# A change to a kernel

A Trainium2 kernel in raw Bass. Each change is traced through the code before it is run; then its result is given, and at the end why.

## The inputs

From the reference program:

~~~python
kernel_name = 'mk_rec_standalone_d1_rec_r8_2b2dd8'
_drawn_inputs = setup_inputs
def setup_inputs(seed: int=0):
    np.random.seed(seed)
    _w = jnp.asarray
    def _rec_inputs():
        import jax
        import jax.numpy as jnp
        _rk = jax.random.key(seed)
        r_features = jax.random.uniform(jax.random.fold_in(_rk, 1), (1024, 2, 5128), jnp.float32, 0.0, 1)
        r_stm = 0.00782532 + 1.00527 * jax.random.normal(jax.random.fold_in(_rk, 2), (1024, 2, 1), jnp.float32)
        return (r_features, r_stm)
    r_features, r_stm = _rec_inputs()
    def _L0_rec_setup():
        import jax, jax.numpy as jnp
        import numpy as np
        B, P, NUM_FEATURES, M = (512, 2, 5128, 512)
        key = jax.random.key(seed)
        ks = jax.random.split(key, 8)
        return {'features': jax.random.uniform(ks[0], (B, P, NUM_FEATURES), dtype=jnp.float32), 'stm': jax.random.normal(ks[1], (B, P, 1), dtype=jnp.float32), 'W_ft': jax.random.normal(ks[2], (M, NUM_FEATURES), dtype=jnp.float32) * 0.01, 'b_ft': jax.random.normal(ks[3], (M,), dtype=jnp.float32) * 0.01, 'W1': jax.random.normal(ks[4], (32, 2 * M), dtype=jnp.float32) * 0.05, 'b1': jax.random.normal(ks[5], (32,), dtype=jnp.float32) * 0.05, 'W2': jax.random.normal(ks[6], (1, 32), dtype=jnp.float32) * 0.1, 'b2': jax.random.normal(ks[7], (1,), dtype=jnp.float32) * 0.1}
    _L0_rec_all = _L0_rec_setup()
    _L0_rec_in = {k: v for k, v in _L0_rec_all.items() if k in ('W_ft', 'b_ft', 'W1', 'b1', 'W2', 'b2')}
    del _L0_rec_all
    return {'r_features': r_features, 'r_stm': r_stm, 'L0_rec_W_ft': _L0_rec_in['W_ft'], 'L0_rec_b_ft': _L0_rec_in['b_ft'], 'L0_rec_W1': _L0_rec_in['W1'], 'L0_rec_b1': _L0_rec_in['b1'], 'L0_rec_W2': _L0_rec_in['W2'], 'L0_rec_b2': _L0_rec_in['b2']}
def setup_inputs(seed=0):
    import zlib
    import numpy as np
    out = dict(_drawn_inputs(seed))
    spreads = {}
    factors = {'L0_rec_b_ft': 2.797}
    for name, (base, spread) in spreads.items():
        noise = np.random.default_rng([zlib.crc32(name.encode()), seed]).standard_normal(out[name].shape)
        drawn = base * np.exp(spread * noise) if base else spread * noise
        out[name] = jnp.asarray(drawn.astype(out[name].dtype))
    for name, factor in factors.items():
        out[name] = (out[name] * factor).astype(out[name].dtype)
    return out
~~~

## The kernel

This version passes the check below.

~~~python
from contextlib import ExitStack
import concourse.bass as bass
from concourse import mybir
F32 = mybir.dt.float32
F32R = mybir.dt.float32r
ALU = mybir.AluOpType
ACT = mybir.ActivationFunctionType
P = 128
BANK = 512
HALF = 256
WARM_UP = 22
K_PAIRS = 20
COLS = 1024
MH = 256
PASSES = 3
STEPS = PASSES * K_PAIRS + K_PAIRS // 2
STAGED = 4
OPEN = 12
RAW = 6
RAW_HOME = 4
HI = 3
OPEN_HALVES = ((0, 0), (1, 0), (2, 0), (0, 1), (3, 0), (1, 1), (2, 1), (3, 1)) + tuple(
    (g, pos) for g in range(STAGED, OPEN) for pos in range(2))
TURN = 2 * K_PAIRS
LATE_S2 = STAGED
CLOSING = ((0, 0, 0, BANK), (1, 1, 0, BANK), (2, 2, 0, BANK), (3, 3, 0, HALF), (3, 4, HALF, BANK))
HALVES = (((0, 0, 0), (1, 1, 4)), ((1, 1, 0), (0, 0, 4)), ((1, 0, 0), (0, 1, 4)), ((0, 0, 0), (1, 1, 0)))
def pass_of(g):
    f = min(g // K_PAIRS, PASSES)
    return f, g - f * K_PAIRS
def feature_net(nc, x_p, w_p, x_rest, w_rest, stm, b_ft, w1_t, b1, w2_t, b2, out):
    L1 = w1_t.shape[2]
    Q = P // L1
    QB = BANK // Q
    M = 2 * MH
    UT = M // P
    PERSP = COLS // BANK
    KT1 = PERSP * UT
    R = 8
    ctx = ExitStack()
    with ctx:
        base = (nc.sbuf_base + 63) // 64 * 64
        place = [base]
        def sb(name, shape, dt=F32, at=None):
            nbytes = 4
            for n in shape[1:]:
                nbytes *= n
            offset = place[0] if at is None else at
            if at is None:
                place[0] += (nbytes + 63) // 64 * 64
            return nc.alloc_sbuf_tensor_at(name, shape, dt, offset=offset)
        def sem(name):
            return ctx.enter_context(nc.semaphore(name))
        CST = 2 * RAW_HOME
        TST = CST + 4
        KEPT = 2 * RAW
        OUT = TST + 8
        xs_at = place[0]
        xs = sb("xs", [P, TST + K_PAIRS, COLS])
        x_lo = [sb("x_lo_home", [P, CST, COLS], F32R, at=xs_at),
                sb("x_lo_early", [P, 4, COLS], F32R, at=xs_at + 4 * CST * COLS),
                sb("x_lo_late", [P, 4, COLS], F32R, at=xs_at + 4 * TST * COLS)]
        ws_at = place[0]
        ws = sb("ws", [P, KEPT + K_PAIRS, MH])
        w_lo = sb("w_lo", [P, RAW, 2, MH], F32R, at=ws_at)
        x_hi = sb("x_hi", [P, HI, 2, COLS], F32R)
        w_hi = sb("w_hi", [P, HI, 2, MH], F32R)
        c_at = place[0]
        c_early = sb("c_early", [P, 2, 2 * COLS])
        c_late = sb("c_late", [P, 2, 2 * COLS], at=xs_at + 4 * CST * COLS)
        c_all = [c_early[:, 0, :], c_early[:, 1, :], c_late[:, 0, :], c_late[:, 1, :]]
        open_x = sb("open_x", [P, STAGED, COLS], at=c_at)
        xr_raw = sb("xr_raw", [P, 2, COLS], at=c_at)
        wr_raw = sb("wr_raw", [P, 2, MH], at=c_at + 8 * COLS)
        xr_low = sb("xr_low", [P, 2, COLS], F32R, at=c_at)
        wr_low = sb("wr_low", [P, 2, MH], F32R, at=c_at + 8 * COLS)
        xr_at = place[0]
        xr = sb("xr", [P, 2, COLS], F32R)
        open_w = sb("open_w", [P, STAGED, MH], at=xr_at)
        wr = sb("wr", [P, 2, MH], F32R)
        stm_at = xs_at + 4 * (TST + 4) * COLS
        stm_all = sb("stm_all", [P, 2, COLS], at=stm_at)
        hid = sb("hid", [P, 2, QB], at=stm_at + 8 * COLS)
        res = sb("res", [Q, 2, QB], at=stm_at + 9 * COLS)
        b_ft_col = sb("b_ft_col", [P, UT])
        w1_sb = sb("w1_sb", [P, KT1, L1])
        b1_col = sb("b1_col", [P, 1])
        zero = sb("zero", [P, QB])
        w2_diag = sb("w2_diag", [P, Q])
        b2_col = sb("b2_col", [Q, 1])
        idle = sb("idle", [P, BANK // 2], mybir.dt.bfloat16)
        sums = ctx.enter_context(nc.psum_tensor("sums", [P, 8, BANK], F32))
        x_loaded = [sem(f"x_loaded{j}") for j in range(RAW)]
        w_loaded = [sem(f"w_loaded{j}") for j in range(RAW)]
        t_loaded = [sem(f"t_loaded{j}") for j in range(RAW)]
        s_loaded = [sem(f"s_loaded{j}") for j in range(RAW)]
        open_w_loaded = [sem(f"open_w_loaded{j}") for j in range(STAGED)]
        open_x_loaded = [sem(f"open_x_loaded{j}") for j in range(STAGED + 1)]
        open_hi = sem("open_hi")
        open_lo = sem("open_lo")
        a_done = sem("a_done")
        x_sum = sem("x_sum")
        w_sum = sem("w_sum")
        s_kept = sem("s_kept")
        x_hi_ready = sem("x_hi_ready")
        w_hi_ready = sem("w_hi_ready")
        x_lo_ready = sem("x_lo_ready")
        w_lo_ready = sem("w_lo_ready")
        step_done = sem("step_done")
        bank_full = sem("bank_full")
        drained = sem("drained")
        seeded = sem("seeded")
        half_moved = sem("half_moved")
        idle_zeroed = sem("idle_zeroed")
        rest_loaded = sem("rest_loaded")
        rest_hi = sem("rest_hi")
        rest_low = sem("rest_low")
        rest_ready = sem("rest_ready")
        rest_full = sem("rest_full")
        const_zeroed = sem("const_zeroed")
        zero_built = sem("zero_built")
        b_loaded = sem("b_loaded")
        head_loaded = sem("head_loaded")
        stm_loaded = sem("stm_loaded")
        c_sum = sem("c_sum")
        act_ready = sem("act_ready")
        last_sum = sem("last_sum")
        l1_seeded = sem("l1_seeded")
        l1_summed = sem("l1_summed")
        hid_ready = sem("hid_ready")
        l2_full = sem("l2_full")
        res_ready = sem("res_ready")
        stored = sem("stored")
        REST_DMAS = P // (2 * R) + Q
        HEAD_DMAS = 1 + 3 * Q
        def slot(g):
            return g % RAW if g < TURN else (g - TURN) % RAW
        def raw_x(g):
            n = slot(g)
            if n < RAW_HOME:
                return 2 * n
            return (CST if g < TURN else TST) + 2 * (n - RAW_HOME)
        def raw_w(g):
            return 2 * slot(g)
        def x_pair(g):
            f, k = pass_of(g)
            i = raw_x(g)
            j = TST + k if f < 2 else i + 1
            return xs[:, i:j + 1:j - i, :]
        def low_x(g):
            n = slot(g)
            if n < RAW_HOME:
                return x_lo[0][:, 2 * n:2 * n + 2, :]
            n = 2 * (n - RAW_HOME)
            return x_lo[1 if g < TURN else 2][:, n:n + 2, :]
        def w_pair(g):
            f, k = pass_of(g)
            i = raw_w(g)
            j = KEPT + k if f == 1 else i + 1
            return ws[:, i:j + 1:j - i, :]
        def loads_x(g):
            f, _ = pass_of(g)
            return 0 if g < STAGED else 2 if f == PASSES else 1
        def loads_w(g):
            f, _ = pass_of(g)
            return 2 if f == PASSES else 1
        def x_count(g):
            return 16 * sum(loads_x(i) for i in range(g + 1) if slot(i) == slot(g))
        def w_count(g):
            return 16 * sum(loads_w(i) for i in range(g + 1) if slot(i) == slot(g))
        def t_count(k):
            return 16 * (k // RAW + 1)
        def later(g):
            return g - OPEN + 1
        def pieces(g, pos):
            if (g, pos) == (0, 0) or (g < STAGED and pos == 1):
                return (0, BANK), (BANK, COLS)
            return ((0, COLS),)
        def halves_before(n):
            return sum(1 + len(pieces(*half)) for half in OPEN_HALVES[:n])
        def x_sums(g):
            return g + 1 + min(g + 1, STAGED)
        def kept_count(g):
            f, k = pass_of(g)
            if f == 0:
                return max(g + 1 - LATE_S2, 0)
            return K_PAIRS - LATE_S2 + k + 1 if f == 1 and k < LATE_S2 else K_PAIRS
        block = ctx.enter_context(nc.Block())
        @block.sync
        def _(sp):
            sp.dma_start(open_x[:, 0, 0:BANK], x_p[0, :, 0, 0:BANK]).then_inc(open_x_loaded[0], 16)
            sp.dma_start(open_x[:, 0, BANK:COLS], x_p[0, :, 0, BANK:COLS]).then_inc(open_x_loaded[STAGED], 16)
            for g, pos in OPEN_HALVES[1:2 * STAGED]:
                if pos == 0:
                    if g > 1:
                        sp.dma_start(open_w[:, g, :], w_p[g, :, 0, :]).then_inc(open_w_loaded[g], 16)
                    sp.dma_start(open_x[:, g, :], x_p[g, :, 0, :]).then_inc(open_x_loaded[g], 16)
                else:
                    sp.dma_start(ws[:, raw_w(g) + 1, :], w_p[g, :, 1, :]).then_inc(w_loaded[g], 16)
                    sp.dma_start(ws[:, KEPT + g, :], w_p[g, :, 2, :]).then_inc(s_loaded[g], 16)
                    sp.dma_start(xs[:, TST + g, :], x_p[g, :, 1, :]).then_inc(t_loaded[g], 16)
            for g in range(STAGED, STEPS):
                f, k = pass_of(g)
                if g in (TURN + RAW_HOME, TURN + RAW_HOME + 1):
                    sp.wait_ge(x_sum, x_sums(TURN + 2 * (g - TURN - RAW_HOME) + 1))
                elif TURN <= g < TURN + RAW_HOME:
                    sp.wait_ge(step_done, g - RAW_HOME + 1)
                elif g >= RAW:
                    sp.wait_ge(step_done, g - RAW + 1)
                i, j, n = raw_w(g), raw_x(g), slot(g)
                if f == 0:
                    sp.dma_start(ws[:, i:i + 2, :], w_p[k, :, 0:2, :]).then_inc(w_loaded[n], 16)
                    sp.dma_start(ws[:, KEPT + k, :], w_p[k, :, 2, :]).then_inc(s_loaded[n], 16)
                    sp.dma_start(xs[:, j, :], x_p[k, :, 0, :]).then_inc(x_loaded[n], 16)
                    sp.dma_start(xs[:, TST + k, :], x_p[k, :, 1, :]).then_inc(t_loaded[n], 16)
                elif f == 1:
                    sp.dma_start(ws[:, i:i + 2, :], w_p[k, :, 0:2, :]).then_inc(w_loaded[n], 16)
                    sp.dma_start(xs[:, j:j + 2, :], x_p[k, :, 1:3, :]).then_inc(x_loaded[n], 16)
                elif f == 2:
                    sp.dma_start(ws[:, i:i + 2, :], w_p[k, :, 2:4, :]).then_inc(w_loaded[n], 16)
                    sp.dma_start(xs[:, j:j + 2, :], x_p[k, :, 2:4, :]).then_inc(x_loaded[n], 16)
                else:
                    for pos in range(2):
                        sp.dma_start(ws[:, i + pos, :], w_p[2 * k + pos, :, 3, :]).then_inc(w_loaded[n], 16)
                        sp.dma_start(xs[:, j + pos, :], x_p[2 * k + pos, :, 3, :]).then_inc(x_loaded[n], 16)
                if g == TURN + 10:
                    sp.wait_ge(x_sum, x_sums(TURN + 5))
                    sp.dma_start(stm_all[:, :, :].rearrange("p h n -> p (h n)"),
                                 stm.rearrange("(a n) -> a n", a=1).broadcast_to([P, 2 * COLS]))\
                        .then_inc(stm_loaded, 16)
            for n, h in enumerate((1, 0)):
                sp.wait_ge(res_ready, n + 1)
                sp.dma_start(out.rearrange("(h q n) -> h q n", h=2, q=Q)[h], res[:, h, :]).then_inc(stored, 16)
            sp.wait_ge(stored, 32)
        @block.gpsimd
        def _(pool):
            pool.memset(zero[:, :], 0.0).then_inc(zero_built, 1)
            pool.memset(w2_diag[:, :], 0.0).then_inc(const_zeroed, 1)
            pool.wait_ge(step_done, 9)
            pool.dma_start(b_ft_col[:, :], b_ft).then_inc(b_loaded, 16)
            pool.dma_start(xr_raw[:, :, :], x_rest).then_inc(rest_loaded, 16)
            pool.dma_start(wr_raw[:, :, :], w_rest).then_inc(rest_loaded, 16)
            pool.dma_start(w1_sb[:, :, :], w1_t).then_inc(head_loaded, 16)
            pool.wait_ge(const_zeroed, 1)
            for q in range(Q):
                pool.dma_start(b1_col[q * L1:(q + 1) * L1, :], b1).then_inc(head_loaded, 16)
                pool.dma_start(w2_diag[q * L1:(q + 1) * L1, q:q + 1], w2_t).then_inc(head_loaded, 16)
                pool.dma_start(b2_col[q:q + 1, :], b2).then_inc(head_loaded, 16)
            pool.wait_ge(rest_low, 1)
            for q in range(2 * R, P, 4 * R):
                pool.dma_start(wr[q:q + 2 * R, :, :].bitcast(F32), wr_low[q:q + 2 * R, :, :].bitcast(F32))\
                    .then_inc(rest_ready, 16)
            pool.wait_ge(rest_low, 2)
            for q in range(R, P, 2 * R):
                pool.dma_start(xr[q:q + R, :, :].bitcast(F32), xr_low[q:q + R, :, :].bitcast(F32))\
                    .then_inc(rest_ready, 16)
        @block.scalar
        def _(sc):
            def open_half(n, g, pos):
                if g >= HI:
                    sc.wait_ge(step_done if pos else a_done, g - HI + 1)
                if pos == 0 and g < STAGED:
                    sc.wait_ge(open_w_loaded[g], 16)
                    nc.scalar.activation(w_hi[:, g % HI, 0, :], open_w[:, g, :], ACT.Copy).then_inc(open_hi, 1)
                    sc.wait_ge(open_x_loaded[g], 16)
                    for i, (a, b) in enumerate(pieces(g, 0)):
                        if i:
                            sc.wait_ge(open_x_loaded[STAGED], 16)
                        nc.scalar.activation(x_hi[:, g % HI, 0, a:b], open_x[:, g, a:b], ACT.Copy).then_inc(open_hi, 1)
                elif pos == 0:
                    sc.wait_ge(w_loaded[slot(g)], w_count(g))
                    nc.scalar.activation(w_hi[:, g % HI, 0, :], ws[:, raw_w(g), :], ACT.Copy).then_inc(open_hi, 1)
                    sc.wait_ge(x_loaded[slot(g)], x_count(g))
                    nc.scalar.activation(x_hi[:, g % HI, 0, :], xs[:, raw_x(g), :], ACT.Copy).then_inc(open_hi, 1)
                else:
                    sc.wait_ge(w_sum, g + 1)
                    nc.scalar.activation(w_hi[:, g % HI, 1, :], ws[:, raw_w(g) + 1, :], ACT.Copy)\
                        .then_inc(open_hi, 1)
                    parts = pieces(g, 1)
                    for i, (a, b) in enumerate(parts):
                        sc.wait_ge(x_sum, x_sums(g) - len(parts) + i + 1)
                        nc.scalar.activation(x_hi[:, g % HI, 1, a:b], xs[:, TST + g, a:b], ACT.Copy)\
                            .then_inc(open_hi, 1)
            def round_step(g):
                f, k = pass_of(g)
                sc.wait_ge(step_done, g - HI + 1)
                if f < PASSES:
                    sc.wait_ge(w_sum, g + 1)
                    if f == 1 and k < LATE_S2:
                        sc.wait_ge(s_kept, kept_count(g))
                else:
                    sc.wait_ge(w_loaded[slot(g)], w_count(g))
                nc.scalar.activation(w_hi[:, g % HI, :, :], w_pair(g), ACT.Copy).then_inc(w_hi_ready, 1)
                if f < PASSES:
                    sc.wait_ge(x_sum, x_sums(g))
                else:
                    sc.wait_ge(x_loaded[slot(g)], x_count(g))
                nc.scalar.activation(x_hi[:, g % HI, :, :], x_pair(g), ACT.Copy).then_inc(x_hi_ready, 1)
            def seed(b):
                sc.wait_ge(drained, 16 + b + 1)
                nc.scalar.activation(sums[:, b, :], c_all[0][:, b * BANK:(b + 1) * BANK], ACT.Identity,
                                     bias=b_ft_col[:, b // 2:b // 2 + 1]).then_inc(seeded, 1)
            def seed_again(b):
                sc.wait_ge(c_sum, 4)
                sc.wait_ge(drained, 16 + b + 1)
                nc.scalar.activation(sums[:, b, :], c_all[3][:, (b - 4) * BANK:(b - 3) * BANK], ACT.Copy)\
                    .then_inc(seeded, 1)
            def drain(f, banks=range(8)):
                for b in banks:
                    if b < 7:
                        sc.wait_ge(bank_full, 7 * f + b + 1)
                    else:
                        sc.wait_ge(step_done, K_PAIRS * (f + 1))
                    half, n = divmod(b, 4)
                    src = sums[:, b, :]
                    cols = slice(n * BANK, (n + 1) * BANK)
                    if f == 0:
                        nc.scalar.activation(c_all[half][:, cols], src, ACT.Copy).then_inc(drained, 1)
                    elif f == 1:
                        bias = b_ft_col[:, 2 + n // 2:3 + n // 2]
                        if half == 0:
                            nc.scalar.activation(c_all[2][:, cols], src, ACT.Copy).then_inc(drained, 1)
                        else:
                            nc.scalar.activation(c_all[3][:, cols], src, ACT.Identity, bias=bias)\
                                .then_inc(drained, 1)
                    else:
                        m = 2 * half + n // 2
                        to = xs[:, OUT + 2 * half + n // 2, (n % 2) * BANK:(n % 2 + 1) * BANK]
                        nc.scalar.activation(to, src, ACT.Identity, bias=b_ft_col[:, m:m + 1])\
                            .then_inc(drained, 1)
                        if 2 <= b <= 3:
                            seed(b - 2)
                        if b == 3:
                            seed(2)
                            seed(3)
            for g in range(2):
                sc.dma_start(open_w[:, g, :], w_p[g, :, 0, :]).then_inc(open_w_loaded[g], 16)
            for n, (g, pos) in enumerate(OPEN_HALVES):
                open_half(n, g, pos)
            for g in range(OPEN, STEPS):
                if g == 14:
                    sc.wait_ge(rest_loaded, 16 * 2)
                    nc.scalar.activation(wr[:, :, :], wr_raw[:, :, :], ACT.Copy).then_inc(rest_hi, 1)
                if g == 15:
                    nc.scalar.activation(xr[:, :, :], xr_raw[:, :, :], ACT.Copy).then_inc(rest_hi, 1)
                if g == K_PAIRS + 2:
                    sc.wait_ge(rest_ready, 16 * REST_DMAS)
                    drain(0)
                if g == TURN + 2:
                    sc.wait_ge(b_loaded, 16)
                    drain(1)
                if g == 3 * K_PAIRS + 1:
                    drain(2, range(4))
                if g == 3 * K_PAIRS + 2:
                    drain(2, range(4, 8))
                if g == 3 * K_PAIRS + 5:
                    for b in range(4, 8):
                        seed_again(b)
                round_step(g)
            sc.wait_ge(head_loaded, 16 * HEAD_DMAS)
            sc.wait_ge(zero_built, 1)
            sc.wait_ge(c_sum, 14)
            for n in range(2):
                nc.scalar.activation(sums[:, 6 + n, 0:QB], zero[:, :], ACT.Identity,
                                     bias=b1_col[:, 0:1]).then_inc(l1_seeded, 1)
            sc.wait_ge(step_done, STEPS - 2)
            nc.scalar.activation(sums[:, 4, HALF:BANK], sums[:, 3, HALF:BANK], ACT.Copy).then_inc(half_moved, 1)
        @block.vector
        def _(dve):
            def open_low(n, g, pos):
                before = halves_before(n)
                if pos == 0 and g < STAGED:
                    w_src, x_src = open_w[:, g, :], open_x[:, g, :]
                elif pos == 0:
                    w_src, x_src = ws[:, raw_w(g), :], xs[:, raw_x(g), :]
                else:
                    w_src, x_src = ws[:, raw_w(g) + 1, :], xs[:, TST + g, :]
                dve.wait_ge(open_hi, before + 1)
                nc.vector.tensor_tensor(w_lo[:, slot(g), pos, :], w_src, w_hi[:, g % HI, pos, :].bitcast(F32),
                                        ALU.subtract).then_inc(open_lo, 1)
                for i, (a, b) in enumerate(pieces(g, pos)):
                    dve.wait_ge(open_hi, before + 2 + i)
                    nc.vector.tensor_tensor(low_x(g)[:, pos, a:b], x_src[:, a:b],
                                            x_hi[:, g % HI, pos, a:b].bitcast(F32), ALU.subtract)\
                        .then_inc(open_lo, 1)
            def sums_of(g):
                f, k = pass_of(g)
                i, j, n = raw_w(g), raw_x(g), slot(g)
                staged = g < STAGED
                dve.wait_ge(w_loaded[n], w_count(g))
                if f == 0:
                    if staged:
                        dve.wait_ge(open_w_loaded[g], 16)
                    dve.wait_ge(s_loaded[n], t_count(k))
                    nc.vector.tensor_tensor(ws[:, i + 1, :], ws[:, i + 1, :], ws[:, KEPT + k, :], ALU.add)\
                        .then_inc(w_sum, 1)
                    dve.wait_ge(t_loaded[n], t_count(k))
                    if staged:
                        dve.wait_ge(open_x_loaded[g], 16)
                        if g == 0:
                            dve.wait_ge(open_x_loaded[STAGED], 16)
                    else:
                        dve.wait_ge(x_loaded[n], x_count(g))
                    b11 = open_x[:, g, :] if staged else xs[:, j, :]
                    for a, b in pieces(g, 1):
                        nc.vector.tensor_tensor(xs[:, TST + k, a:b], xs[:, TST + k, a:b], b11[:, a:b],
                                                ALU.subtract).then_inc(x_sum, 1)
                    if k >= LATE_S2:
                        dve.wait_ge(w_sum, g + 1)
                        nc.vector.tensor_tensor(ws[:, KEPT + k, :], ws[:, i + 1, :], ws[:, i, :], ALU.subtract)\
                            .then_inc(s_kept, 1)
                elif f == 1:
                    nc.vector.tensor_tensor(ws[:, i, :], ws[:, i, :], ws[:, i + 1, :], ALU.subtract)\
                        .then_inc(w_sum, 1)
                    if k < LATE_S2:
                        dve.wait_ge(w_sum, g + 1)
                        nc.vector.tensor_tensor(ws[:, KEPT + k, :], ws[:, KEPT + k, :], ws[:, i, :], ALU.subtract)\
                            .then_inc(s_kept, 1)
                    dve.wait_ge(x_loaded[n], x_count(g))
                    nc.vector.tensor_tensor(x_pair(g), xs[:, j + 1:j + 2, :].broadcast_to([P, 2, COLS]),
                                            x_pair(g), ALU.subtract).then_inc(x_sum, 1)
                elif f == 2:
                    dve.wait_ge(s_kept, K_PAIRS)
                    nc.vector.tensor_tensor(ws[:, i + 1, :], ws[:, i + 1, :], ws[:, KEPT + k, :], ALU.subtract)\
                        .then_inc(w_sum, 1)
                    dve.wait_ge(x_loaded[n], x_count(g))
                    nc.vector.tensor_tensor(xs[:, j + 1, :], xs[:, j + 1, :], xs[:, TST + k, :], ALU.subtract)\
                        .then_inc(x_sum, 1)
            def low_step(g):
                dve.wait_ge(s_kept, kept_count(g))
                dve.wait_ge(w_hi_ready, later(g))
                nc.vector.tensor_tensor(w_lo[:, slot(g), :, :], w_pair(g),
                                        w_hi[:, g % HI, :, :].bitcast(F32), ALU.subtract).then_inc(w_lo_ready, 1)
                dve.wait_ge(x_hi_ready, later(g))
                nc.vector.tensor_tensor(low_x(g), x_pair(g),
                                        x_hi[:, g % HI, :, :].bitcast(F32), ALU.subtract).then_inc(x_lo_ready, 1)
            def combine(block_, m, other, after):
                cols = slice(m * COLS, (m + 1) * COLS)
                dve.wait_ge(drained, after)
                nc.vector.tensor_tensor(c_all[block_][:, cols], c_all[block_][:, cols], other, ALU.add)\
                    .then_inc(c_sum, 1)
            def scale(block_, h, m, src, summed):
                cols = slice(m * COLS, (m + 1) * COLS)
                dve.wait_ge(stm_loaded, 16)
                dve.wait_ge(c_sum, summed)
                nc.vector.tensor_tensor(c_all[block_][:, cols], src, stm_all[:, h, :], ALU.mult)\
                    .then_inc(c_sum, 1)
            def clip(block_, summed):
                dve.wait_ge(c_sum, summed)
                nc.vector.tensor_scalar(c_all[block_][:, :], c_all[block_][:, :], 0.0, 1.0, ALU.max, ALU.min)\
                    .then_inc(act_ready, 1)
            def hidden(n, h):
                dve.wait_ge(l1_summed, n + 1)
                nc.vector.tensor_scalar(hid[:, h, :], sums[:, 6 + n, 0:QB], 0.0, 1.0,
                                        ALU.max, ALU.min).then_inc(hid_ready, 1)
            def result(n, h):
                dve.wait_ge(head_loaded, 16 * HEAD_DMAS)
                dve.wait_ge(l2_full, n + 1)
                nc.vector.tensor_scalar(res[:, h, :], sums[0:Q, 4 + n, 0:QB],
                                        b2_col[:, 0:1], None, ALU.add).then_inc(res_ready, 1)
            nc.vector.memset(idle[:, :], 0.0).then_inc(idle_zeroed, 1)
            for n, (g, pos) in enumerate(OPEN_HALVES):
                if pos if g < STAGED else not pos:
                    sums_of(g)
                open_low(n, g, pos)
            sums_of(OPEN)
            fourth = PASSES * K_PAIRS
            for g in range(OPEN, STEPS):
                low_first = TURN - 1 <= g < TURN + 3
                if low_first:
                    low_step(g)
                if g + 1 < STEPS:
                    sums_of(g + 1)
                if not low_first:
                    low_step(g)
                if g == 14:
                    dve.wait_ge(rest_hi, 1)
                    nc.vector.tensor_tensor(wr_low[:, :, :], wr_raw[:, :, :], wr[:, :, :].bitcast(F32),
                                            ALU.subtract).then_inc(rest_low, 1)
                if g == 15:
                    dve.wait_ge(rest_hi, 2)
                    nc.vector.tensor_tensor(xr_low[:, :, :], xr_raw[:, :, :], xr[:, :, :].bitcast(F32),
                                            ALU.subtract).then_inc(rest_low, 1)
                for m in range(2):
                    cols = slice(m * COLS, (m + 1) * COLS)
                    if g == TURN + 5 + m:
                        combine(3, m, c_all[2][:, cols], 16)
                    if g == TURN + 8 + m:
                        dve.wait_ge(c_sum, m + 1)
                        combine(3, m, c_all[1][:, cols], 16)
                    if g == fourth:
                        combine(1, m, xs[:, OUT + m, :], 20)
                    if g == fourth + 1:
                        scale(1, 1, m, c_all[1][:, cols], m + 5)
                    if g == fourth + 3:
                        combine(2, m, xs[:, OUT + 2 + m, :], 24)
                    if g == fourth + 4:
                        scale(2, 0, m, c_all[2][:, cols], m + 9)
                if g == fourth + 2:
                    clip(1, 8)
                if g == fourth + 5:
                    clip(2, 12)
                    dve.wait_ge(rest_full, 1)
                    for m in range(2):
                        scale(3, 1, m, sums[:, 4 + 2 * m:6 + 2 * m, :].rearrange("p b n -> p (b n)"), 12)
                if g == fourth + 6:
                    clip(3, 14)
            hidden(0, 1)
            for n, (b, src, lo, hi) in enumerate(CLOSING):
                cols = slice(b * BANK + lo, b * BANK + hi)
                dve.wait_ge(bank_full, 7 * PASSES + n + 1)
                nc.vector.scalar_tensor_tensor(out=c_all[0][:, cols], in0=sums[:, src, lo:hi], scalar=1.0,
                                               in1=stm_all[:, 0, (b % 2) * BANK + lo:(b % 2) * BANK + hi],
                                               op0=ALU.mult, op1=ALU.mult).then_inc(last_sum, 1)
                dve.wait_ge(last_sum, n + 1)
                nc.vector.tensor_scalar(c_all[0][:, cols], c_all[0][:, cols], 0.0, 1.0, ALU.max, ALU.min)\
                    .then_inc(act_ready, 1)
            hidden(1, 0)
            result(0, 1)
            result(1, 0)
        @block.tensor
        def _(pe):
            def product(bank, w, x, m, c, start, stop=False):
                return nc.tensor.matmul(sums[:, bank, :], w[:, m * P:(m + 1) * P], x[:, c * BANK:(c + 1) * BANK],
                                        start=start, stop=stop, skip_group_check=True)
            def operands(g, wpos, xpos):
                return (w_hi[:, g % HI, wpos, :], w_lo[:, slot(g), wpos, :],
                        x_hi[:, g % HI, xpos, :], low_x(g)[:, xpos, :])
            def open_products(n, g, pos):
                before = halves_before(n)
                _, _, bank = HALVES[0][pos]
                wh, wl, xh, xl = operands(g, pos, pos)
                split = len(pieces(g, pos)) > 1
                groups = ((0,), (1,)) if split else ((0, 1),)
                for i, cs in enumerate(groups):
                    pe.wait_ge(open_hi, before + 2 + i)
                    for c in cs:
                        for m in range(2):
                            product(bank + m * 2 + c, wh, xh, m, c, g == 0)
                    pe.wait_ge(open_lo, before + 1)
                    for m in range(2):
                        for c in cs:
                            product(bank + m * 2 + c, wl, xh, m, c, False)
                    pe.wait_ge(open_lo, before + 2 + i)
                    for c in cs:
                        for m in range(2):
                            mm = product(bank + m * 2 + c, wh, xl, m, c, False)
                mm.then_inc(step_done if pos else a_done, 1)
            def step(g):
                f, k = pass_of(g)
                last = g == STEPS - 1 or (f < PASSES and k == K_PAIRS - 1)
                for n, (wpos, xpos, bank) in enumerate(HALVES[f]):
                    wh, wl, xh, xl = operands(g, wpos, xpos)
                    first = k == 0 and (n == 0 or f < PASSES)
                    start = first and (f == 0 or (f == 1 and bank == 4))
                    if n == 0:
                        pe.wait_ge(w_hi_ready, later(g))
                        pe.wait_ge(x_hi_ready, later(g))
                        if last:
                            pe.wait_ge(w_lo_ready, later(g))
                            pe.wait_ge(x_lo_ready, later(g))
                    for m in range(2):
                        for c in range(PERSP):
                            b = bank + m * 2 + c
                            if first:
                                if f < PASSES:
                                    pe.wait_ge(drained, 8 * (f - 1) + b + 1)
                                else:
                                    pe.wait_ge(seeded, b + 1)
                            product(b, wh, xh, m, c, start)
                            if last and f < PASSES:
                                product(b, wh, xl, m, c, False)
                                mm = product(b, wl, xh, m, c, False, stop=True)
                                if not (n == 1 and m == 1 and c == PERSP - 1):
                                    mm.then_inc(bank_full, 1)
                        if last and f < PASSES:
                            continue
                        if n == 0 and m == 0 and not last:
                            pe.wait_ge(w_lo_ready, later(g))
                            pe.wait_ge(x_lo_ready, later(g))
                        for c in range(PERSP):
                            product(bank + m * 2 + c, wh, xl, m, c, False)
                        for c in range(PERSP):
                            mm = product(bank + m * 2 + c, wl, xh, m, c, False)
                mm.then_inc(step_done, 1)
            def closing():
                pe.wait_ge(w_lo_ready, later(STEPS - 1))
                pe.wait_ge(x_lo_ready, later(STEPS - 1))
                for n, (b, dst, lo, hi) in enumerate(CLOSING):
                    m, c = divmod(b, PERSP)
                    if b == 3:
                        pe.wait_ge(half_moved, 1)
                    for g in (STEPS - 2, STEPS - 1):
                        for pos in range(2):
                            wh, wl, xh, xl = operands(g, pos, pos)
                            for w, x in ((wh, xh), (wh, xl), (wl, xh)):
                                mm = nc.tensor.matmul(sums[:, dst, lo:hi], w[:, m * P:(m + 1) * P],
                                                      x[:, c * BANK + lo:c * BANK + hi], start=False,
                                                      stop=g == STEPS - 1 and pos == 1, skip_group_check=True)
                    mm.then_inc(bank_full, 1)
                first_layer(1, 2, 3)
                for n, (b, _, lo, hi) in enumerate(CLOSING):
                    pe.wait_ge(act_ready, 3 + n + 1)
                    mm = first_layer(1, 0, b, lo // QB, hi // QB)
                mm.then_inc(l1_summed, 1)
                second_layer(0, 1)
                second_layer(1, 0)
            def rest_rows(bank, w_block, h):
                for m in range(2):
                    for c in range(PERSP):
                        q = 32 * (m * 2 + c)
                        mm = nc.tensor.matmul(sums[:, bank + m * 2 + c, :],
                                              wr[q:q + 32, w_block, m * P:(m + 1) * P],
                                              xr[q:q + 32, h, c * BANK:(c + 1) * BANK], start=False, stop=False,
                                              skip_group_check=True)
                return mm
            def first_layer(n, block_, b, q_from=0, q_to=Q):
                m, c = divmod(b, PERSP)
                k = c * UT + 2 * (block_ // 2) + m
                for q in range(q_from, q_to):
                    mm = nc.tensor.matmul(sums[q * L1:(q + 1) * L1, 6 + n, 0:QB], w1_sb[:, k, :],
                                          c_all[block_][:, b * BANK + q * QB:b * BANK + (q + 1) * QB],
                                          start=False, stop=b == 3 and block_ in (0, 3),
                                          skip_group_check=True)
                return mm
            def second_layer(n, h):
                pe.wait_ge(hid_ready, n + 1)
                nc.tensor.matmul(sums[0:Q, 4 + n, 0:QB], w2_diag[:, :], hid[:, h, :],
                                 start=True, stop=True).then_inc(l2_full, 1)
            pe.wait_ge(idle_zeroed, 1)
            for _ in range(WARM_UP):
                nc.tensor.matmul(sums[:, 7, 0:BANK // 2], idle[:, 0:P], idle[:, :], start=True, stop=True)
            for n, (g, pos) in enumerate(OPEN_HALVES):
                open_products(n, g, pos)
            for g in range(OPEN, STEPS - 2):
                step(g)
                if g == TURN + 9:
                    pe.wait_ge(rest_ready, 16 * REST_DMAS)
                    rest_rows(0, 0, 1)
                    rest_rows(4, 1, 0)
                if g == PASSES * K_PAIRS + 3:
                    pe.wait_ge(seeded, 8)
                    rest_rows(4, 1, 1).then_inc(rest_full, 1)
                    rest_rows(0, 0, 0)
            pe.wait_ge(head_loaded, 16 * HEAD_DMAS)
            pe.wait_ge(l1_seeded, 2)
            pe.wait_ge(act_ready, 3)
            for b in range(4):
                first_layer(0, 1, b)
            for b in range(4):
                mm = first_layer(0, 3, b)
            mm.then_inc(l1_summed, 1)
            for b in range(3):
                first_layer(1, 2, b)
            closing()
def kernel(**inputs):
    import numpy as np
    import concourse.bacc as bacc
    from concourse.bass_utils import run_bass_kernel_spmd
    arr = {k: np.asarray(v) for k, v in inputs.items()}
    x = arr["r_features"]
    w = arr["L0_rec_W_ft"]
    B, PERSP, F = x.shape
    half = B // 2
    full = 2 * K_PAIRS * P
    x_t = x.reshape(2, half, PERSP, F).transpose(3, 0, 2, 1).reshape(F, 2, PERSP * half)
    x_k = x_t[:full].reshape(K_PAIRS, 2, P, 2, COLS)
    x_p = np.stack([x_k[:, 0, :, 0], x_k[:, 0, :, 1], x_k[:, 1, :, 1], x_k[:, 1, :, 0]], axis=2)
    w_k = w.T[:full].reshape(K_PAIRS, 2, P, 2, MH)
    w_p = np.stack([w_k[:, 0, :, 0], w_k[:, 0, :, 1], w_k[:, 1, :, 1], w_k[:, 1, :, 0]], axis=2)
    rest = F - full
    x_rest = np.ascontiguousarray(np.tile(x_t[full:], (P // rest, 1, 1)))
    w_rest = np.ascontiguousarray(np.tile(w.T[full:].reshape(rest, 2, MH), (P // rest, 1, 1)))
    laid_out = {
        "x_p": np.ascontiguousarray(x_p),
        "w_p": np.ascontiguousarray(w_p),
        "x_rest": x_rest,
        "w_rest": w_rest,
        "stm": np.ascontiguousarray(
            arr["r_stm"].reshape(2, half, PERSP).transpose(0, 2, 1)).reshape(-1),
        "b_ft": np.ascontiguousarray(arr["L0_rec_b_ft"].reshape(-1, 128).T),
        "w1_t": np.ascontiguousarray(arr["L0_rec_W1"].T.reshape(-1, 128, 32).transpose(1, 0, 2)),
        "b1": arr["L0_rec_b1"].reshape(-1, 1),
        "w2_t": np.ascontiguousarray(arr["L0_rec_W2"].T),
        "b2": arr["L0_rec_b2"].reshape(1, 1),
    }
    nc = bacc.Bacc("TRN2", target_bir_lowering=False, num_devices=1, dynamic_dma_scratch_size=4096)
    args = [nc.dram_tensor(k, a.shape, mybir.dt.from_np(a.dtype), kind="ExternalInput").ap()
            for k, a in laid_out.items()]
    out = nc.dram_tensor("out", (B,), F32, kind="ExternalOutput").ap()
    feature_net(nc, *args, out)
    r = run_bass_kernel_spmd(nc, [laid_out], core_ids=[0])
    return r.results[0]["out"].reshape(B, 1)
~~~

## The check

Each version is built for the chip and then run in the instruction-level simulator with its race detector on. The run must end, and the outputs must be finite and agree with the reference within bounds. A version can fail by a data race, a semaphore race, a deadlock, NaN or inf, wrong values, a read of memory that it has not written, or a refusal by the build. The simulator fills memory that was never written with NaN and refuses most reads of bytes that still belong to an earlier tile.

## Change 1, to the kernel above

~~~diff
--- before.py
+++ after.py
@@ -32,6 +32,7 @@
     L1 = w1_t.shape[2]
     Q = P // L1
     QB = BANK // Q
+    QH = HALF // Q
     M = 2 * MH
     UT = M // P
     PERSP = COLS // BANK
@@ -230,7 +231,8 @@
                         .then_inc(stm_loaded, 16)
             for n, h in enumerate((1, 0)):
                 sp.wait_ge(res_ready, n + 1)
-                sp.dma_start(out.rearrange("(h q n) -> h q n", h=2, q=Q)[h], res[:, h, :]).then_inc(stored, 16)
+                sp.dma_start(out.rearrange("(h a q n) -> h q a n", h=2, a=2, q=Q)[h],
+                             res[:, h, :].rearrange("q (a n) -> q a n", a=2)).then_inc(stored, 16)
             sp.wait_ge(stored, 32)
         @block.gpsimd
         def _(pool):
@@ -449,13 +451,13 @@
                 dve.wait_ge(c_sum, summed)
                 nc.vector.tensor_scalar(c_all[block_][:, :], c_all[block_][:, :], 0.0, 1.0, ALU.max, ALU.min)\
                     .then_inc(act_ready, 1)
-            def hidden(n, h):
-                dve.wait_ge(l1_summed, n + 1)
-                nc.vector.tensor_scalar(hid[:, h, :], sums[:, 6 + n, 0:QB], 0.0, 1.0,
+            def hidden(n, h, summed, lo, hi):
+                dve.wait_ge(l1_summed, summed)
+                nc.vector.tensor_scalar(hid[:, h, lo:hi], sums[:, 6 + n, lo:hi], 0.0, 1.0,
                                         ALU.max, ALU.min).then_inc(hid_ready, 1)
-            def result(n, h):
+            def result(n, h, full):
                 dve.wait_ge(head_loaded, 16 * HEAD_DMAS)
-                dve.wait_ge(l2_full, n + 1)
+                dve.wait_ge(l2_full, full)
                 nc.vector.tensor_scalar(res[:, h, :], sums[0:Q, 4 + n, 0:QB],
                                         b2_col[:, 0:1], None, ALU.add).then_inc(res_ready, 1)
             nc.vector.memset(idle[:, :], 0.0).then_inc(idle_zeroed, 1)
@@ -505,7 +507,7 @@
                         scale(3, 1, m, sums[:, 4 + 2 * m:6 + 2 * m, :].rearrange("p b n -> p (b n)"), 12)
                 if g == fourth + 6:
                     clip(3, 14)
-            hidden(0, 1)
+            hidden(0, 1, 1, 0, QB)
             for n, (b, src, lo, hi) in enumerate(CLOSING):
                 cols = slice(b * BANK + lo, b * BANK + hi)
                 dve.wait_ge(bank_full, 7 * PASSES + n + 1)
@@ -515,9 +517,10 @@
                 dve.wait_ge(last_sum, n + 1)
                 nc.vector.tensor_scalar(c_all[0][:, cols], c_all[0][:, cols], 0.0, 1.0, ALU.max, ALU.min)\
                     .then_inc(act_ready, 1)
-            hidden(1, 0)
-            result(0, 1)
-            result(1, 0)
+            hidden(1, 0, 2, 0, QH)
+            hidden(1, 0, 3, QH, QB)
+            result(0, 1, 1)
+            result(1, 0, 3)
         @block.tensor
         def _(pe):
             def product(bank, w, x, m, c, start, stop=False):
@@ -601,10 +604,12 @@
                 first_layer(1, 2, 3)
                 for n, (b, _, lo, hi) in enumerate(CLOSING):
                     pe.wait_ge(act_ready, 3 + n + 1)
-                    mm = first_layer(1, 0, b, lo // QB, hi // QB)
-                mm.then_inc(l1_summed, 1)
-                second_layer(0, 1)
-                second_layer(1, 0)
+                    mm = first_layer(1, 0, b, lo // HALF, hi // HALF)
+                    if b == 3:
+                        mm.then_inc(l1_summed, 1)
+                second_layer(0, 1, 1, 0, QB)
+                second_layer(1, 0, 2, 0, QH)
+                second_layer(1, 0, 3, QH, QB)
             def rest_rows(bank, w_block, h):
                 for m in range(2):
                     for c in range(PERSP):
@@ -614,19 +619,20 @@
                                               xr[q:q + 32, h, c * BANK:(c + 1) * BANK], start=False, stop=False,
                                               skip_group_check=True)
                 return mm
-            def first_layer(n, block_, b, q_from=0, q_to=Q):
+            def first_layer(n, block_, b, lo=0, hi=2):
                 m, c = divmod(b, PERSP)
                 k = c * UT + 2 * (block_ // 2) + m
-                for q in range(q_from, q_to):
-                    mm = nc.tensor.matmul(sums[q * L1:(q + 1) * L1, 6 + n, 0:QB], w1_sb[:, k, :],
-                                          c_all[block_][:, b * BANK + q * QB:b * BANK + (q + 1) * QB],
-                                          start=False, stop=b == 3 and block_ in (0, 3),
-                                          skip_group_check=True)
+                x = c_all[block_][:, b * BANK:(b + 1) * BANK].rearrange("p (a q n) -> p a q n", a=2, q=Q)
+                for q in range(Q):
+                    mm = nc.tensor.matmul(
+                        sums[q * L1:(q + 1) * L1, 6 + n, lo * QH:hi * QH].rearrange("p (a n) -> p a n", n=QH),
+                        w1_sb[:, k, :], x[:, lo:hi, q, :], start=False, stop=b == 3 and block_ in (0, 3),
+                        skip_group_check=True)
                 return mm
-            def second_layer(n, h):
-                pe.wait_ge(hid_ready, n + 1)
-                nc.tensor.matmul(sums[0:Q, 4 + n, 0:QB], w2_diag[:, :], hid[:, h, :],
-                                 start=True, stop=True).then_inc(l2_full, 1)
+            def second_layer(n, h, ready, lo, hi):
+                pe.wait_ge(hid_ready, ready)
+                nc.tensor.matmul(sums[0:Q, 4 + n, lo:hi], w2_diag[:, :], hid[:, h, lo:hi],
+                                 start=lo == 0, stop=True, skip_group_check=True).then_inc(l2_full, 1)
             pe.wait_ge(idle_zeroed, 1)
             for _ in range(WARM_UP):
                 nc.tensor.matmul(sums[:, 7, 0:BANK // 2], idle[:, 0:P], idle[:, :], start=True, stop=True)
~~~

### Trace

1. Hunks in diff order.
 - `QH = HALF // Q` is added.
 - The store of `out` becomes `"(h a q n) -> h q a n"` with `res` split as `q (a n)`.
 - `hidden` takes a count and a column range.
 - `result` takes a count for `l2_full`.
 - The call `hidden(0, 1)` gets `1, 0, QB`.
 - `hidden(1, 0)` splits into columns 0:QH at `l1_summed` 2 and QH:QB at 3. The results wait for `l2_full` 1 and 3.
 - In `closing`, `first_layer` gets `lo // HALF, hi // HALF`, and `l1_summed` rises after each entry with b == 3. There are now three `second_layer` calls.
 - `first_layer` has a new column map into banks 6 and 7.
 - `second_layer` takes a range, with `start=lo == 0`, in banks 4 and 5.

2. Sizes and the new column map. L1 = 32, so Q = 4, QB = 128 and QH = 64. Are inputs and outputs permuted alike? In `first_layer`, column a*256 + q*64 + n of a 512-column block goes to partitions 32q..32q+31, column a*64 + n. `w2_diag` turns these into row q, and `res[q, h, a*64+n]` is stored at h*512 + a*256 + q*64 + n. That is the original column. For h=1, q=3, a=1, n=63 the address is 512+256+192+63 = 1023, the last element. The map agrees for both halves, since `first_layer(0, ...)` uses it too.

3. Shapes and legality. For lo=0, hi=2 the output is 32 partitions by [2, 64] and the moving operand is 128 partitions by [2, 64] with an outer step of 256 elements. For lo=1, hi=2 both are [1, 64], with output columns 64:128. Partitions still come from dim 0 and the output starts at 0, 32, 64 or 96. The matmuls write PSUM in F32 and read SBUF. The DMA has [4, 2, 64] on both sides, with a contiguous last dim. All of these are legal.

4. Do the closing ranges cover every column once? The CLOSING entries give (b=0: 0,2), (1: 0,2), (2: 0,2), (3: 0,1), (3: 1,2). Entry 3 reads columns 0:256 of block 3, which the fourth clip has written. Entry 4 reads 256:512 after the fifth clip. Entry 3 waits for `act_ready` 7 and entry 4 for 8, so each half is clipped before it is read. The seed covers `sums[:, 6 + n, 0:QB]`, so all 128 columns of bank 7 have their bias before PE passes `l1_seeded` 2.

5. Written bits in the first layer. All of its matmuls use `start=False`. Bank 7 was last started in pass 1 by full 512-column products on all 128 partitions, so the bits at 0:128 are set and the seed is added to. `stop=True` on entry 3 before entry 4 writes its columns changes nothing on the chip, because the Trainium skill's PSUM page says `last_mm` has no observable effect there; the matmuls also carry `skip_group_check=True`.

6. Bits in the second layer. `second_layer(1, 0, 2, 0, QH)` uses `start=True` on `sums[0:4, 5, 0:64]`, clearing the bits of bank 5 in quadrant 0. The next call, `start=False` on columns 64:128, finds clear bits and overwrites. The first call's data at 0:64 stays. The values in bank 5 are right.

7. Semaphore values. `l1_summed` is 1 after `first_layer(0, 3, 3)`, 2 after entry 3 and 3 after entry 4. `hid_ready` runs 1, 2, 3 in DVE order. `l2_full` runs 1, 2, 3 in PE order. Each has one incrementing engine. Is there a cycle? DVE does the five closing pairs, waits for `l1_summed` 2 and 3, then `l2_full` 1 and 3. PE does all five entries before it waits for `hid_ready` 1, 2, 3, and those need only `l1_summed`. No cycle exists.

8. Banks in the second layer. `second_layer(0, 1, ...)` writes bank 4. DVE's last closing read of bank 4, `sums[:, 4, HALF:BANK]`, precedes the fifth clip, through `last_sum` 5. PE has passed `act_ready` 8, so that write is ordered. PE's writes of bank 5 can run while DVE reads bank 7 in `hidden`, which is a different bank. `result(1, 0, 3)` waits for both bank 5 matmuls, and `result(0, 1, 1)` reads bank 4 while PE may write bank 5.

9. Banks in the split `hidden`. Before the change, the one `hidden(1, 0)` waited for `l1_summed` 2, raised by the last matmul into bank 7. Now the first half runs `dve.wait_ge(l1_summed, 2)` and reads `sums[:, 7, 0:64]` on all 128 partitions. The increment to 2 sits on entry 3's last matmul, the one at q = 3. Entry 4 then issues four matmuls into `sums[q*32:(q+1)*32, 7, 64:128]`, covering all four quadrants. Does anything put those four before or after the DVE read?

10. Following the waits around that point: PE starts entry 4's matmuls after `act_ready` 8, raised by DVE's fifth clip. DVE's next instruction after that clip is the first-half `hidden`, which needs only `l1_summed` 2. PE waits for neither `hid_ready` 2 nor anything else of that read before entry 4. DVE does not wait for `l1_summed` 3 until the second half. So after the fifth clip one engine may read bank 7 while the other writes it, with no edge in either direction.

11. Could entry 3 finish so late that the read follows entry 4 anyway? Entry 3's matmuls are released by `act_ready` 7, before DVE's 256-column multiply and clip of entry 4. They are four 64-column matmuls, and PE then stands at `act_ready` 8. Even if they finish late, `l1_summed` 2 comes before entry 4's matmuls, and that alone releases DVE. Both engines are thus set free at nearly the same moment.

12. Do disjoint columns help? The bytes 0:64 and 64:128 do not overlap, so the values read are complete. The Trainium skill's PSUM page, however, counts a TensorE write beside a VectorE read in one bank × quadrant as a collision even at disjoint columns, and asks for guarding by bank × quadrant. Columns 0:128 of F32 all lie in bank 7. The surrounding code keeps to this: `CLOSING` sends the second half of block 3 to bank 4 and `half_moved` orders that copy, so DVE can read bank 3 while PE writes bank 4. The first layer has no such second bank.

13. Weighing the findings. The column map, shapes, bits and counts hold, and no deadlock or unwritten read appears. The first-half `hidden` of bank 7 and entry 4's matmuls into bank 7 are unordered on every schedule and released together. The forecast is a reported PSUM bank conflict there. The remaining doubt is whether the detector reports disjoint columns of one bank.

Verdict before the run: it fails with a data race (chance of passing: 17 in 100).

### Result

The version failed with a data race.

~~~text
PsumBankConflict: PSUM bank conflict (core 0): DVE READ(sums) and the earlier PE WRITE(sums) both use PSUM bank 7, partitions 0-31, and nothing orders them: the earlier instruction is PE instruction #1795 and engine DVE is only synchronized with PE instructions through #1794.
Prior Instruction I-3871 :  PE Matmult wait:S[act_ready]>=8 out=[dt.float32@sums_set+3648:[[4096, 32], [1, 64]]] in=[dt.float32@c_early_57_set+1792:[[4096, 128], [1, 64]], dt.float32@w1_sb_71_set+160:[[256, 128], [1, 32]]] start_tensor_calc=False stop_tensor_calc=True tile_size=(128, 32) tile_position=(0, 0) 
Current Instruction I-1720 : DVE TensorScalarPtr wait:S[l1_summed]>=2 out=[dt.float32@hid_68_set:[[256, 128], [1, 64]]] in=[dt.float32@sums_set+3584:[[4096, 128], [1, 64]], 0, 1] op0=AluOpType.max reverse0=False op1=AluOpType.min reverse1=False apply_transpose=False is_tensor_scalar_addr=False is_scalar_tensor_tensor=False is_tensor_tensor_scan=False negate_second_output=False  update:S[hid_ready]++1
~~~

## Trying a fix

Step 10 found this: PE #1795, entry 4's write at `act_ready` 8, and DVE's `l1_summed` 2 read of bank 7, partitions 0-31, are unordered. The second half needs another bank; bank 5 is free once the second layer's second output moves to bank 6.

~~~diff
--- before.py
+++ after.py
@@ -363,6 +363,6 @@
             sc.wait_ge(zero_built, 1)
             sc.wait_ge(c_sum, 14)
-            for n in range(2):
-                nc.scalar.activation(sums[:, 6 + n, 0:QB], zero[:, :], ACT.Identity,
+            for bank in (6, 7, 5):
+                nc.scalar.activation(sums[:, bank, 0:QB], zero[:, :], ACT.Identity,
                                      bias=b1_col[:, 0:1]).then_inc(l1_seeded, 1)
             sc.wait_ge(step_done, STEPS - 2)
@@ -454,10 +454,10 @@
             def hidden(n, h, summed, lo, hi):
                 dve.wait_ge(l1_summed, summed)
-                nc.vector.tensor_scalar(hid[:, h, lo:hi], sums[:, 6 + n, lo:hi], 0.0, 1.0,
+                nc.vector.tensor_scalar(hid[:, h, lo:hi], sums[:, 6 + n - 2 * (lo // QH), lo:hi], 0.0, 1.0,
                                         ALU.max, ALU.min).then_inc(hid_ready, 1)
             def result(n, h, full):
                 dve.wait_ge(head_loaded, 16 * HEAD_DMAS)
                 dve.wait_ge(l2_full, full)
-                nc.vector.tensor_scalar(res[:, h, :], sums[0:Q, 4 + n, 0:QB],
+                nc.vector.tensor_scalar(res[:, h, :], sums[0:Q, 4 + 2 * n, 0:QB],
                                         b2_col[:, 0:1], None, ALU.add).then_inc(res_ready, 1)
             nc.vector.memset(idle[:, :], 0.0).then_inc(idle_zeroed, 1)
@@ -624,13 +624,15 @@
                 k = c * UT + 2 * (block_ // 2) + m
                 x = c_all[block_][:, b * BANK:(b + 1) * BANK].rearrange("p (a q n) -> p a q n", a=2, q=Q)
-                for q in range(Q):
-                    mm = nc.tensor.matmul(
-                        sums[q * L1:(q + 1) * L1, 6 + n, lo * QH:hi * QH].rearrange("p (a n) -> p a n", n=QH),
-                        w1_sb[:, k, :], x[:, lo:hi, q, :], start=False, stop=b == 3 and block_ in (0, 3),
-                        skip_group_check=True)
+                spans = [(7 - 2 * a, a, a + 1) for a in range(lo, hi)] if n else [(6, lo, hi)]
+                for bank, s, e in spans:
+                    for q in range(Q):
+                        mm = nc.tensor.matmul(
+                            sums[q * L1:(q + 1) * L1, bank, s * QH:e * QH].rearrange("p (a n) -> p a n", n=QH),
+                            w1_sb[:, k, :], x[:, s:e, q, :], start=False, stop=b == 3 and block_ in (0, 3),
+                            skip_group_check=True)
                 return mm
             def second_layer(n, h, ready, lo, hi):
                 pe.wait_ge(hid_ready, ready)
-                nc.tensor.matmul(sums[0:Q, 4 + n, lo:hi], w2_diag[:, :], hid[:, h, lo:hi],
+                nc.tensor.matmul(sums[0:Q, 4 + 2 * n, lo:hi], w2_diag[:, :], hid[:, h, lo:hi],
                                  start=lo == 0, stop=True, skip_group_check=True).then_inc(l2_full, 1)
             pe.wait_ge(idle_zeroed, 1)
@@ -650,5 +652,5 @@
                     rest_rows(0, 0, 0)
             pe.wait_ge(head_loaded, 16 * HEAD_DMAS)
-            pe.wait_ge(l1_seeded, 2)
+            pe.wait_ge(l1_seeded, 3)
             pe.wait_ge(act_ready, 3)
             for b in range(4):
~~~

Entry 4 now writes only bank 5 while the first-half read uses bank 7. The new seed of bank 5 follows `c_sum` 14, and PE waits for `l1_seeded` 3; that bank's written bits are still set. Second-layer writes of bank 6 follow `hid_ready` 2, hence DVE's read of that bank. The counts of `l1_summed`, `hid_ready` and `l2_full` stay. The remaining risk is the not yet exercised split second layer or store. Chance of passing: 88 in 100.

The patched version passed the check.

The run confirms that the patched version passes, with the split second layer and the permuted store in use; it was not run on a chip. The patch cures the fault: each bank that DVE reads in `hidden` has no later unordered PE write. The early first-half read stays. It gives up the single two-span matmul in the seven full-width `first_layer(1, ...)` calls, 28 matmuls more, and adds one seed.

## Why change 1 failed

The deciding rule is in the Trainium skill's PSUM page: two engines must be ordered by bank × quadrant, not by address. Before the change, one increment after all the first-layer matmuls into bank 7 released one full-width read, so every write of that bank came before it. By that page, if the accesses overlap in time on a chip, the run raises `PSUM_COLLISION` and the read gets mostly wrong data (not run).

The trace in hindsight. Steps 9 and 10 decided it, and step 12 supplied the rule that disjoint columns do not help. The message confirms that the detector reports disjoint columns, which was step 13's remaining doubt. Recounted: QH = 64, the last store address 1023, `act_ready` 7 and 8, `hid_ready` 1 to 3. The patched version keeps the column map of steps 2 and 3, so its pass supports that map. It also keeps the split second layer of step 6, moved from bank 5 to bank 6, so the pass supports the argument that `start=False` on columns 64:128 overwrites.

To carry over. When a PSUM read is split so that its first part starts before the last matmuls of the same bank, check that each later write into that bank × quadrant is ordered with the read, even where the columns are disjoint. The same check applies to any two accesses of one bank × quadrant by different engines.
